# A change to a kernel

A Trainium2 kernel in raw Bass. Each change is traced through the code before it is run; then its result is given, and at the end why.

## The inputs

From the reference program:

~~~python
kernel_name = 'mk_rec_standalone_d1_rec_r8_6dc839'
~~~

The reference program's inputs, by name, type and shape:

~~~text
r_Xi: int32 [2048, 32]
L0_rec_Xv: float32 [2048, 32, 1]
L0_rec_tables: float32 [32, 6250, 64]
L0_rec_Wqkv: float32 [3, 192, 64]
L0_rec_bqkv: float32 [3, 192]
L0_rec_Wo: float32 [3, 64, 64]
L0_rec_bo: float32 [3, 64]
L0_rec_Wr: float32 [64, 64]
L0_rec_br: float32 [64]
L0_rec_gamma: float32 [64]
L0_rec_beta: float32 [64]
L0_rec_Wf: float32 [2048, 1]
L0_rec_bf: float32 [1]
L0_rec_W1: float32 [2048, 1024]
L0_rec_b1: float32 [1024]
L0_rec_W2: float32 [1024, 512]
L0_rec_b2: float32 [512]
L0_rec_Wd: float32 [512, 1]
L0_rec_bd: float32 [1]
~~~

## The kernel

This version passes the check below. Parts that the changes do not touch are left out, as marked.

~~~python
from contextlib import ExitStack
import concourse.bass as bass
from concourse import mybir
F32 = mybir.dt.float32
BF16 = mybir.dt.bfloat16
I32 = mybir.dt.int32
ALU = mybir.AluOpType
ACT = mybir.ActivationFunctionType
AX = mybir.AxisListType
B, F, V, E, H, L = 2048, 32, 6250, 64, 4, 3
HD = E // H
D1, D2 = 1024, 512
P = 128
NJ = B // P
NDG = NJ // 2
PAIRS = 16
TOK = PAIRS * F
NT = B // (2 * PAIRS)
PB = P // PAIRS
PQ = PAIRS // 4
# ... lines 21 to 27 stand in the diff
EPS = 1e-5
SCALE = 1.0 / float(HD) ** 0.5
VC = E + H
def build(nc, Xi, Xv, tables, WqkvT, bqkv, WoT, bo, WrT, br, gamma, beta, Wf, bf,
          W1, b1, W2, b2, Wd, bd, ident_in, out):
    xT_dram = nc.dram_tensor("xT_scratch", (NT, P, TOK), F32, kind="Internal").ap()
    v_dram = nc.dram_tensor("v_scratch", (2, P, TOK), F32, kind="Internal").ap()
    with ExitStack() as ctx:
        def sb(name, shape, dt=F32, to=ctx):
            return to.enter_context(nc.sbuf_tensor(name, shape, dt))
        def sem(name):
            return ctx.enter_context(nc.semaphore(name))
        bank = [ctx.enter_context(nc.psum_tensor(f"bank{i}", [P, 512], F32)) for i in range(8)]
        ident = sb("ident", [P, P])
        dnn = sb("dnn", [P, NJ])
        wd_b = sb("wd_b", [P, D2])
        misc_loaded = sem("misc_loaded")
        phase_one(nc, ctx, sb, sem, bank, ident, dnn, wd_b, misc_loaded, xT_dram,
                  Xi, Xv, tables, W1, b1, W2, b2, Wd, ident_in)
        phase_two(nc, ctx, sb, sem, bank, ident, dnn, xT_dram, v_dram,
                  WqkvT, bqkv, WoT, bo, WrT, br, gamma, beta, Wf, bf, bd, out)
def phase_one(nc, ctx, sb, sem, bank, ident, dnn, wd_b, misc_loaded, xT_dram,
              Xi, Xv, tables, W1, b1, W2, b2, Wd, ident_in):
    with ExitStack() as ph:
# ... lines 52 to 58 left out
        xi = s1("xi", [P, NJ * F], I32)
        base = s1("base", [P, NJ * F], I32)
        neg = s1("neg", [P, NJ * F], I32)
        xv = s1("xv", [P, NJ * F])
        idx = [s1(f"idx{u}", [P, 2 * F], I32) for u in range(2)]
        emb = [s1(f"emb{u}", [P, 2, F, E]) for u in range(2)]
        pairs = s1("pairs", [P, F, 2, E])
        xt = s1("xt", [P, P, F])
        et = [s1(f"et{g}", [P, KC, P]) for g in range(2)]
        turn = s1("turn", [1, 1])
# ... lines 69 to 72 left out
        logit = s1("logit", [P, 1])
# ... lines 74 to 99 left out
        def _(sp):
            sp.dma_start(xi[:], Xi.rearrange("(p j) f -> p (j f)", j=NJ)).then_inc(setup_loaded, 16)
            sp.dma_start(xv[:], Xv.rearrange("(p j) f o -> p (j f o)", j=NJ)).then_inc(setup_loaded, 16)
            sp.dma_start(ident[:], ident_in).then_inc(setup_loaded, 16)
            sp.dma_start(b1r[:], b1.rearrange("(o n) -> o n", o=1)).then_inc(w_loaded, 16)
            sp.dma_start(b2r[:], b2.rearrange("(o n) -> o n", o=1)).then_inc(w_loaded, 16)
            sp.dma_start(wd_b[:], Wd.rearrange("n o -> (n o)").partition_broadcast(P)).then_inc(w_loaded, 16)
            sp.dma_start(w1[:], W1.rearrange("(c p) n -> p c n", p=P)).then_inc(w_loaded, 16)
            sp.dma_start(w2[:], W2.rearrange("(c p) n -> p c n", p=P)).then_inc(w_loaded, 16)
            with sp.Fori(0, NDG // 2) as k:
                for u in range(2):
                    sp.wait_ge(xt_banks, 2 + 8 * (2 * k + u + 1))
                    sp.dma_start(xT_dram[bass.ds((2 * k + u) * PB, PB)].rearrange("t p c -> p t c"),
                                 xt[:, :, :].rearrange("p (t a) f -> p t (a f)", t=PB)
                                 ).then_inc(xt_stored, 16)
            sp.wait_ge(xt_stored, 16 * NDG)
        @block.gpsimd
        def _(pool):
            pool.iota(base[:], [[0, NJ], [V, F]], base=0, channel_multiplier=0).then_inc(base_ready, 1)
            pool.memset(turn[:], 0.0).then_inc(base_ready, 1)
# ... lines 120 to 122 left out
            for u in range(2):
                gather(nc, pool, u, u, idx, xi, idx_cur, emb, rows, gathered, turn, gather_turn)
            with pool.Fori(1, NDG // 2) as k:
                for u in range(2):
                    pool.wait_ge(gathered[u], 32 * F * k)
                    pool.wait_ge(emb_read, 2 * k + u - 1)
                    gather(nc, pool, 2 * k + u, u, idx, xi, idx_cur, emb, rows, gathered, turn, gather_turn)
        @block.vector
        def _(dve):
# ... lines 132 to 134 left out
            dve.tensor_scalar(neg[:], xi[:], 0.0, float(V), ALU.is_lt, ALU.mult).then_inc(idx_all, 1)
            dve.wait_ge(idx_all, 1)
            dve.tensor_tensor(neg[:], xi[:], neg[:], ALU.add).then_inc(idx_all, 1)
# ... lines 138 to 140 left out
            dve.tensor_tensor(xi[:], neg[:], base[:], ALU.add).then_inc(idx_all, 1)
            dve.wait_ge(w_loaded, 80)
            with dve.Fori(0, NDG // 2) as k:
                for u in range(2):
                    d = 2 * k + u
                    dve.wait_ge(gathered[u], 32 * F * (k + 1))
                    xvd = xv[:, bass.ds(d * 2 * F, 2 * F)].rearrange("p (n o) -> p n o", o=1)\
                        .to_broadcast([P, 2 * F, E])
                    dve.wait_ge(xt_turned, 8 * d)
                    dve.tensor_tensor(pairs[:].rearrange("p f g e -> p g f e"), emb[u][:],
                                      xvd.rearrange("p (g f) e -> p g f e", g=2), ALU.mult).then_inc(pairs_ready, 1)
                    dve.wait_ge(pairs_ready, d + 1)
                    flat = emb[u][:, :, :, :].rearrange("p g f e -> p (g f) e")
                    dve.tensor_tensor(flat, flat, xvd, ALU.mult).then_inc(emb_scaled, 1)
                    for g in range(2):
                        j = 2 * d + g
                        for c in range(4):
                            dve.wait_ge(et_turned, 4 * j + c + 1)
                            dve.tensor_copy(et[g][:, 4 * c:4 * c + 4, :],
                                            bank[2 + c % 2][:, :].rearrange("p (a b) -> p a b", a=4)
                                            ).then_inc(et_copied, 1)
                    for g in range(2):
                        j = 2 * d + g
                        for c in range(2):
                            dve.wait_ge(h1t_turned, 2 * j + c + 1)
                            dve.tensor_copy(h1t[:, 4 * c:4 * c + 4, :],
                                            bank[2 + c][:, :].rearrange("p (a b) -> p a b", a=4)
                                            ).then_inc(h1t_copied, 1)
                        dve.wait_ge(h2_relu, j + 1)
                        dve.tensor_tensor_reduce(h2w[:], h2[:], wd_b[:], 1.0, 0.0, ALU.mult, ALU.add,
                                                 logit[:]).then_inc(dnn_done, 1)
                        dve.wait_ge(dnn_done, j + 1)
                        dve.tensor_copy(dnn[:, bass.ds(j, 1)], logit[:]).then_inc(dnn_stored, 1)
                        dve.wait_ge(dnn_stored, j + 1)
        @block.scalar
        def _(act):
            act.wait_ge(ones_ready, 1)
            act.activation(h2[0:1, 0:P], ones1[:], ACT.Copy).then_inc(xt_banks, 2)
            with act.Fori(0, NDG // 2) as k:
                for u in range(2):
                    d = 2 * k + u
                    act.wait_ge(xt_stored, 16 * d)
                    for c in range(8):
                        act.wait_ge(xt_turned, 8 * d + c + 1)
                        act.activation(xt[:, :, 4 * c:4 * c + 4].rearrange("p a f -> p f a"),
                                       bank[c % 2][:, :].rearrange("p (f a) -> p f a", f=4),
                                       ACT.Copy).then_inc(xt_banks, 1)
                    for g in range(2):
                        j = 2 * d + g
                        for n in range(2):
# ... lines 191 to 193 left out
                            act.activation(h1[:, 512 * n:512 * n + 512], bank[4 + n][:, :],
                                           ACT.Relu).then_inc(h1_relu, 1)
                        act.wait_ge(h2_done, j + 1)
                        act.wait_ge(dnn_done, j)
                        act.activation(h2[:], bank[6][:, :], ACT.Relu).then_inc(h2_relu, 1)
        @block.tensor
        def _(pe):
# ... lines 201 to 203 left out
            with pe.Fori(0, NDG // 2) as k:
                for u in range(2):
                    d = 2 * k + u
                    pe.wait_ge(pairs_ready, d + 1)
                    for c in range(8):
                        pe.wait_ge(xt_banks, 8 * d + c + 1)
                        for i in range(4):
                            last = pe.transpose(bank[c % 2][:, P * i:P * i + P],
                                                pairs[:, 4 * c + i, :, :], ident[:])
                        last.then_inc(xt_turned, 1)
                    for g in range(2):
                        j = 2 * d + g
                        pe.wait_ge(emb_scaled, d + 1)
                        for c in range(4):
                            if c >= 2:
                                pe.wait_ge(et_copied, 4 * j + c - 1)
                            elif g == 1:
# ... lines 221 to 223 left out
                            for i in range(4):
                                m = 4 * c + i
                                last = pe.transpose(bank[2 + c % 2][:, P * i:P * i + P],
                                                    emb[u][:, g, 2 * m:2 * m + 2, :], ident[:])
                            last.then_inc(et_turned, 1)
                        if g == 1:
                            pe.transpose(bank[7][:, 0:P], ident[:], ident[:]).then_inc(emb_read, 1)
                    for g in range(2):
# ... lines 232 to 237 left out
                        for n in range(2):
                            cols = slice(512 * n, 512 * n + 512)
                            pe.matmul(bank[4 + n][:, :], ones1[:], b1r[:, cols], start=True, stop=False)
                            for c in range(KC):
                                last = pe.matmul(bank[4 + n][:, :], et[g][:, c, :], w1[:, c, cols],
                                                 start=False, stop=(c == KC - 1))
                            last.then_inc(h1_done, 1)
# ... lines 245 to 247 left out
                        for c in range(2):
                            for i in range(4):
                                m = 4 * c + i
                                last = pe.transpose(bank[2 + c][:, P * i:P * i + P],
                                                    h1[:, P * m:P * m + P], ident[:])
                            last.then_inc(h1t_turned, 1)
                        pe.wait_ge(h2_relu, j)
                        pe.matmul(bank[6][:, :], ones1[:], b2r[:], start=True, stop=False)
                        pe.wait_ge(h1t_copied, 2 * j + 2)
                        for c in range(KC2):
                            last = pe.matmul(bank[6][:, :], h1t[:, c, :], w2[:, c, :],
                                             start=False, stop=(c == KC2 - 1))
                        last.then_inc(h2_done, 1)
def gather(nc, pool, d, u, idx, xi, idx_cur, emb, rows, gathered, turn, gather_turn):
    pool.tensor_copy(idx[u][:], xi[:, bass.ds(d * 2 * F, 2 * F)]).then_inc(idx_cur, 1)
    pool.wait_ge(idx_cur, d + 1)
    pool.tensor_tensor(turn[:], turn[:], turn[:], ALU.mult).then_inc(gather_turn, 1)
    for g in range(2):
        for f in range(F):
            pool.indirect_dma_start(emb[u][:, g, f, :], None, rows,
                                    bass.IndirectOffsetOnAxis(idx[u][:, g * F + f:g * F + f + 1], 0)
                                    ).then_inc(gathered[u], 16)
def phase_two(nc, ctx, sb, sem, bank, ident, dnn, xT_dram, v_dram,
              WqkvT, bqkv, WoT, bo, WrT, br, gamma, beta, Wf, bf, bd, out):
    w = sb("w", [P, L, 5 * P])
# ... lines 273 to 281 stand in the diff
    wf = sb("wf", [P, F])
    bfd = sb("bfd", [P, 2])
    bias_f = sb("bias_f", [3, L, 2, 512])
    bias_t = sb("bias_t", [3, L, 2, 512])
    part = [sb(f"bias_part{i}", [3, L, 2, 512], BF16) for i in range(3)]
    bias3 = sb("bias3", [3, L, 2, 512], BF16)
    ones3 = sb("ones3", [3, P], BF16)
    mhalf = sb("mhalf", [P, 2 * PQ])
    turn = sb("turn2", [1, 1])
    x = [sb(f"x{i}", [P, TOK]) for i in range(INFLIGHT)]
# ... lines 292 to 300 stand in the diff
    smax = sb("smax", [P, 2, PAIRS])
    s = sb("s", [P, 2, PAIRS, F])
    pr = sb("pr", [P, 2, PAIRS * F])
    pt = [sb(f"pt{i}", [P, 2, PAIRS * F]) for i in range(2)]
    rden = sb("rden", [P, 2 * PQ, H])
    on = sb("on", [P, 2 * PQ, E])
    ot = sb("ot", [P, TOK])
    y = sb("y", [P, 2 * PQ, E])
    ysum = sb("ysum", [P, 2 * PQ])
    cen = sb("cen", [P, 2 * PQ, E])
    sq = sb("sq", [P, 2 * PQ, E])
    sqs = sb("sqs", [P, 2 * PQ])
    var = sb("var", [P, 2 * PQ])
    rstd = sb("rstd", [P, 2 * PQ])
    xn = sb("xn", [P, 2 * PQ, E])
# ... lines 316 to 323 stand in the diff
    x_loaded = [sem(f"x_loaded{i}") for i in range(INFLIGHT)]
    v_stored = [sem(f"v_stored{i}") for i in range(2)]
    v_loaded = [sem(f"v_loaded{i}") for i in range(2)]
    def after(b, k, per=1):
        return (b + 1) * per + BODY * per * k
    def after2(b, k, per):
        return (b // 2 + 1) * per + BODY // 2 * per * k
    def over_slots(eng, stages):
        for m in range(LEAD):
            stages(m, 0)
# ... lines 334 to 340 stand in the diff
    block = ctx.enter_context(nc.Block())
    @block.sync
    def _(sp):
        sp.wait_ge(S["consts_zeroed"], 1)
        for l in range(L):
            for g in range(2):
                rows = slice(E * g, E * g + E)
                for col, part_w in ((QC, WqkvT[l, :, 0:E]), (KCOL, WqkvT[l, :, E:2 * E]),
                                    (VR, WqkvT[l, :, 2 * E:3 * E]), (VR + P, WrT), (OC, WoT[l])):
                    sp.dma_start(w[rows, l, col + E * g:col + E * g + E], part_w).then_inc(S["consts_loaded"], 16)
                with nc.allow_non_contiguous_dma(reason="64 bias values"):
                    sp.dma_start(bq[rows, l:l + 1], bqkv[l, 0:E].rearrange("(e o) -> e o", o=1)).then_inc(S["consts_loaded"], 16)
                    sp.dma_start(bk[rows, l:l + 1], bqkv[l, E:2 * E].rearrange("(e o) -> e o", o=1)).then_inc(S["consts_loaded"], 16)
            for a in range(2):
                for g in range(2):
                    for o, src in ((0, bqkv[l, 2 * E:3 * E]), (P, br)):
                        c0 = 256 * a + o + E * g
                        sp.dma_start(bias_f[:, l, 0, c0:c0 + E], src.partition_broadcast(3)).then_inc(S["consts_loaded"], 16)
            for a in range(8):
                sp.dma_start(bias_f[:, l, 1, E * a:E * a + E], bo[l].partition_broadcast(3)).then_inc(S["consts_loaded"], 16)
        with nc.allow_non_contiguous_dma(reason="small constants"):
            for g in range(2):
                rows = slice(E * g, E * g + E)
                sp.dma_start(gam[rows, :], gamma.rearrange("(e o) -> e o", o=1)).then_inc(S["consts_loaded"], 16)
                sp.dma_start(bet[rows, :], beta.rearrange("(e o) -> e o", o=1)).then_inc(S["consts_loaded"], 16)
                sp.dma_start(wf[rows, :], Wf.rearrange("(f e) o -> e (f o)", e=E)).then_inc(S["consts_loaded"], 16)
            sp.dma_start(bfd[:, 0:1], bf.partition_broadcast(P)).then_inc(S["consts_loaded"], 16)
            sp.dma_start(bfd[:, 1:2], bd.partition_broadcast(P)).then_inc(S["consts_loaded"], 16)
        def load_x(b, k):
            i = b % INFLIGHT
            turn = b // BODY
            if k is not 0 or b >= INFLIGHT:
                sp.wait_ge(S["vr_done"], after(b - INFLIGHT, k))
            sp.dma_start(x[i][:], xT_dram[bass.ds((turn + k) * INFLIGHT + i, 1)].rearrange("t p c -> (t p) c")
                         if k is not 0 else xT_dram[turn * INFLIGHT + i]).then_inc(x_loaded[i], 16)
        def stages(m, k):
# ... lines 377 to 389 stand in the diff
                                 src[h]).then_inc(v_loaded[i], 16)
        for b in range(2):
            load_x(b, 0)
        over_slots(sp, stages)
        sp.wait_ge(S["res_step"], 3)
        sp.dma_start(out.rearrange("(p j) o -> p (j o)", j=NJ), res[:]).then_inc(S["out_stored"], 16)
        sp.wait_ge(S["out_stored"], 16)
    n_consts = 16 * (L * (2 * 7 + 8 + 8) + 6 + 2)
    @block.gpsimd
    def _(pool):
        pool.memset(w[:], 0.0).then_inc(S["consts_zeroed"], 1)
        pool.memset(mhalf[:], -0.5).then_inc(S["ones_set"], 1)
        pool.memset(turn[:], 0.0).then_inc(S["ones_set"], 1)
        pool.wait_ge(S["ones_set"], 2)
        pool.wait_ge(S["consts_ready"], 1)
# ... lines 405 to 417 stand in the diff
        over_slots(pool, stages)
    @block.scalar
# ... lines 420 to 485 stand in the diff
        for i in range(2):
            dve.memset(vbd[i][:, :, :, :], 0.0).then_inc(S["vbd_zeroed"], 1)
        dve.wait_ge(S["vbd_zeroed"], 2)
        for i in range(2):
            for h in range(H):
                last = dve.memset(vbd[i][F * h:F * h + F, :, E + h:E + h + 1, :], 1.0)
        last.then_inc(S["vbd_ready"], 1)
        dve.tensor_reduce(gmask[:], ident[:].rearrange("p (g c) -> p g c", g=2), AX.X, ALU.add).then_inc(S["bias_step"], 1)
# ... lines 494 to 503 stand in the diff
        dve.wait_ge(S["bias_step"], 8)
        dve.tensor_copy(part[1][:], bias_t[:]).then_inc(S["bias_step"], 1)
        dve.wait_ge(S["bias_step"], 9)
        dve.tensor_tensor(part[2][:], bias_t[:], part[1][:], ALU.subtract).then_inc(S["bias_step"], 1)
        dve.tensor_scalar(bias3[:], part[0][:], ident[0:3, 0:1], None, ALU.mult).then_inc(S["bias_step"], 1)
        for i in range(1, 3):
            dve.wait_ge(S["bias_step"], 10 + i)
            dve.scalar_tensor_tensor(bias3[:].rearrange("p l a c -> p (l a c)"),
                                     part[i][:].rearrange("p l a c -> p (l a c)"), ident[0:3, i:i + 1],
# ... lines 513 to 579 stand in the diff
                if n >= 1:
                    dve.wait_ge(S["ot_done"], after(n - 1, k))
                for a in range(2):
                    last = dve.reciprocal(rden[:, PQ * a:PQ * a + PQ, :],
                                          bank[6 + a][:, 0:4 * VC].rearrange("p (a c) -> p a c", a=4)[:, :, E:VC])
                last.then_inc(S["rden_ready"], 1)
                dve.wait_ge(S["rden_ready"], after(n, k))
                for a in range(2):
                    last = dve.tensor_tensor(
                        on[:, PQ * a:PQ * a + PQ, :].rearrange("p a (h d) -> p a h d", h=H),
                        bank[6 + a][:, 0:4 * VC].rearrange("p (a c) -> p a c", a=4)[:, :, 0:E]
                        .rearrange("p a (h d) -> p a h d", h=H),
# ... lines 592 to 615 stand in the diff
            dve.wait_ge(S["res_step"], i + 1)
            dve.tensor_scalar(res[:], res[:], bfd[:, i:i + 1], None, ALU.add).then_inc(S["res_step"], 1)
    @block.tensor
    def _(pe):
        pe.wait_ge(S["consts_ready"], 1)
# ... lines 621 to 682 stand in the diff
                        for g in range(2):
                            c = VC * (2 * (a % 2) + g)
                            i = 2 * pair + g
                            last = pe.matmul(bank[6 + a // 2][F * p4:F * p4 + F, c:c + VC],
                                             pt[n % 2][:, i // 16, F * (i % 16):F * (i % 16) + F],
                                             vbd[n % 2][:, p4, :, PQ * g + a], start=True, stop=True)
# ... lines 689 to 704 stand in the diff
def kernel(**inputs):
    import numpy as np
    import concourse.bacc as bacc
    from concourse.bass_utils import run_bass_kernel_spmd as run
    def n(name):
        return np.asarray(inputs["L0_rec_" + name])
    arrays = {
        "Xi": np.ascontiguousarray(inputs["r_Xi"]),
        "Xv": n("Xv"), "tables": n("tables"),
        "WqkvT": np.ascontiguousarray(n("Wqkv").transpose(0, 2, 1)),
        "bqkv": n("bqkv"),
        "WoT": np.ascontiguousarray(n("Wo").transpose(0, 2, 1)),
        "bo": n("bo"),
        "WrT": np.ascontiguousarray(n("Wr").T),
        "br": n("br"), "gamma": n("gamma"), "beta": n("beta"),
        "Wf": n("Wf"), "bf": n("bf"), "W1": n("W1"), "b1": n("b1"),
        "W2": n("W2"), "b2": n("b2"), "Wd": n("Wd"), "bd": n("bd"),
        "ident": np.eye(P, dtype=np.float32),
# ... lines 723 to 730 left out
~~~

## The check

Each version is built for the chip and then run in the instruction-level simulator with its race detector on. The run must end, and the outputs must be finite and agree with the reference within bounds. A version can fail by a data race, a semaphore race, a deadlock, NaN or inf, wrong values, a read of memory that it has not written, or a refusal by the build. The simulator fills memory that was never written with NaN and refuses most reads of bytes that still belong to an earlier tile.

## Change 1, to the kernel above

~~~diff
--- before.py
+++ after.py
@@ -21,7 +21,7 @@
 SLOTS = NT * L
 INFLIGHT = 4
 BODY = INFLIGHT * L
-LEAD = 4
+LEAD = 5
 TURNS = (SLOTS - LEAD) // BODY
 KC = F * E // P
 KC2 = D1 // P
@@ -273,9 +273,9 @@
     QC, KCOL, VR, OC = 0, P, 2 * P, 4 * P
     bq = sb("bq", [P, L])
     bk = sb("bk", [P, L])
-    bqs = sb("bqs", [P, L])
-    bkm = sb("bkm", [P, L, 2])
+    bqm = sb("bqm", [P, L, 2])
     gmask = sb("gmask", [P, 2])
+    qmask = sb("qmask", [P, 2])
     hmask = sb("hmask", [P, H])
     gam = sb("gam", [P, 1])
     bet = sb("bet", [P, 1])
@@ -292,9 +292,9 @@
     xf = sb("xf", [P, PAIRS, F])
     xw = sb("xw", [P, PAIRS, F])
     z = sb("z", [P, NT * PAIRS])
-    q = sb("q", [P, TOK])
-    qbd = [sb(f"qbd{i}", [P, PAIRS, H, F]) for i in range(2)]
-    kbd = [sb(f"kbd{i}", [P, 2, TOK]) for i in range(2)]
+    kt = sb("kt", [P, TOK])
+    qg = [sb(f"qg{i}", [P, PAIRS, 2, F]) for i in range(2)]
+    kh = [sb(f"kh{i}", [P, PAIRS, H, F]) for i in range(2)]
     v = [sb(f"v{i}", [P, E, 2, PQ]) for i in range(2)]
     vbd = [sb(f"vbd{i}", [P, 4, VC, 2 * PQ]) for i in range(2)]
     r = [sb(f"r{i}", [P, PQ, P]) for i in range(4)]
@@ -316,8 +316,8 @@
     res = sb("res", [P, NJ])
     names = """consts_zeroed consts_loaded wf_loaded ones_set bias_step consts_ready vbd_zeroed vbd_ready
         k_done q_done vr_done s_done0 s_done1 pv_done ot_done o_done xt_done
-        k_ready q_ready qbd_turn qbd_ready r_ready v_ready ot_ready x_ready
-        max_step s_sub0 s_sub1 exp_done0 exp_done1 pt_ready0 pt_ready1
+        k_ready q_ready kh_turn kh_ready r_ready v_ready ot_ready x_ready
+        max_step s_sub0 s_sub1 exp_done0 exp_done1 pt_turned0 pt_turned1 pt_ready0 pt_ready1
         rden_ready on_ready y_sum_ready y_ready ysum_ready cen_ready sq_ready sqs_ready var_ready
         rstd_ready xn_ready xw_ready z_ready att_done res_step out_stored""".split()
     S = {n: sem(n) for n in names}
@@ -334,7 +334,7 @@
         with eng.Fori(0, TURNS) as k:
             for m in range(LEAD, LEAD + BODY):
                 stages(m, k)
-        for m in range(LEAD + BODY * TURNS, SLOTS + 3):
+        for m in range(LEAD + BODY * TURNS, SLOTS + 4):
             stages(m, 0)
     def live(n):
         return 0 <= n < SLOTS
@@ -377,13 +377,14 @@
             n = m + 2
             if live(n) and (n % BODY) < INFLIGHT:
                 load_x(n, k)
-            if live(m):
-                i = m % 2
-                if m < 2:
+            if live(m - 1):
+                n = m - 1
+                i = n % 2
+                if n < 2:
                     sp.wait_ge(S["vbd_ready"], 1)
-                sp.wait_ge(S["v_ready"], after(m, k))
+                sp.wait_ge(S["v_ready"], after(n, k))
                 sp.dma_start(v_dram[i], v[i][:, :, :, :].rearrange("p e g a -> p (e g a)")).then_inc(v_stored[i], 16)
-                sp.wait_ge(v_stored[i], after2(m, k, 16))
+                sp.wait_ge(v_stored[i], after2(n, k, 16))
                 src = v_dram[i].rearrange("(a t) (h c) -> h t a c", a=4, h=H)
                 for h in range(H):
                     sp.dma_start(vbd[i][F * h:F * h + F, :, HD * h:HD * h + HD, :].rearrange("t a d c -> t a (d c)"),
@@ -405,13 +406,14 @@
         def stages(m, k):
             if live(m):
                 i = m % 2
-                pool.wait_ge(S["q_ready"], after(m, k))
+                pool.wait_ge(S["k_ready"], after(m, k))
                 if m >= 2:
                     pool.wait_ge(S["s_done1"], after(m - 2, k))
-                pool.tensor_tensor(turn[:], turn[:], turn[:], ALU.mult).then_inc(S["qbd_turn"], 1)
+                pool.tensor_tensor(turn[:], turn[:], turn[:], ALU.mult).then_inc(S["kh_turn"], 1)
                 for h in range(H):
-                    last = pool.tensor_scalar(qbd[i][:, :, h, :], q[:].rearrange("p (a f) -> p a f", f=F), hmask[:, h:h + 1], 1.0, ALU.mult, ALU.mult)
-                last.then_inc(S["qbd_ready"], 1)
+                    last = pool.tensor_scalar(kh[i][:, :, h, :], kt[:].rearrange("p (a f) -> p a f", f=F),
+                                              hmask[:, h:h + 1], 1.0, ALU.mult, ALU.mult)
+                last.then_inc(S["kh_ready"], 1)
             if live(m - 3):
                 pool.wait_ge(S["var_ready"], after(m - 3, k))
                 pool.tensor_tensor(rstd[:], var[:], mhalf[:], ALU.pow).then_inc(S["rstd_ready"], 1)
@@ -420,66 +422,73 @@
     def _(act):
         act.wait_ge(S["consts_ready"], 1)
         def stages(m, k):
+            if live(m - 1):
+                n = m - 1
+                act.wait_ge(S["vr_done"], after(n, k))
+                if n >= 2:
+                    act.wait_ge(v_stored[n % 2], after2(n - 2, k, 16))
+                    act.wait_ge(S["pv_done"], after(n - 2, k))
+                for a in range(2):
+                    last = act.activation(v[n % 2][:, :, :, 2 * a:2 * a + 2].rearrange("p e g a -> p a g e"),
+                                          bank[2 + a][:, :].rearrange("p (a c) -> p a c", a=2)[:, :, 0:P]
+                                          .rearrange("p a (g e) -> p a g e", g=2), ACT.Copy)
+                last.then_inc(S["v_ready"], 1)
+                if n >= 4:
+                    act.wait_ge(S["y_sum_ready"], after(n - 4, k))
+                for a in range(2):
+                    last = act.activation(r[n % 4][:, 2 * a:2 * a + 2, :],
+                                          bank[2 + a][:, :].rearrange("p (a c) -> p a c", a=2)[:, :, P:2 * P], ACT.Relu)
+                last.then_inc(S["r_ready"], 1)
+            if live(m - 4):
+                n = m - 4
+                act.wait_ge(S["xt_done"], after(n, k))
+                if n % BODY // INFLIGHT == L - 1:
+                    act.wait_ge(S["xw_ready"], 1 + INFLIGHT * (n // BODY + k) + n % INFLIGHT)
+                    dst = xf[:, :, :].rearrange("p a f -> p (a f)")
+                else:
+                    dst = x[n % INFLIGHT][:]
+                act.activation(dst, bank[1][:, :], ACT.Identity, bias=bet[:, 0:1], scale=gam[:, 0:1]).then_inc(S["x_ready"], 1)
+            if live(m - 1):
+                exp(m - 1, k, 0)
             if live(m - 3):
                 act.wait_ge(S["ot_done"], after(m - 3, k))
                 if m >= 4:
                     act.wait_ge(S["o_done"], after(m - 4, k))
                 act.activation(ot[:], bank[0][:, :], ACT.Copy).then_inc(S["ot_ready"], 1)
+            if live(m - 1):
+                exp(m - 1, k, 1)
             if live(m):
                 l = m % BODY // INFLIGHT
                 act.wait_ge(S["k_done"], after(m, k))
+                if m >= 1:
+                    act.wait_ge(S["kh_ready"], after(m - 1, k))
+                act.activation(kt[:], bank[1][:, :], ACT.Identity, bias=bk[:, l:l + 1]).then_inc(S["k_ready"], 1)
+                act.wait_ge(S["q_done"], after(m, k))
                 if m >= 2:
                     act.wait_ge(S["s_done1"], after(m - 2, k))
                 for g in range(2):
-                    last = act.activation(kbd[m % 2][:, g, :], bank[1][:, :], ACT.Identity,
-                                          bias=bkm[:, l, g:g + 1], scale=gmask[:, g:g + 1])
-                last.then_inc(S["k_ready"], 1)
-            if live(m - 1):
-                act.wait_ge(S["s_sub0"], after(m - 1, k))
-                if m >= 2:
-                    act.wait_ge(S["pt_ready0"], after(m - 2, k))
-                act.activation(pr[:, 0, :], s[:, 0, :, :].rearrange("p a b -> p (a b)"), ACT.Exp).then_inc(S["exp_done0"], 1)
-            if live(m):
-                act.wait_ge(S["q_done"], after(m, k))
-                if m >= 1:
-                    act.wait_ge(S["qbd_ready"], after(m - 1, k))
-                act.activation(q[:], bank[0][:, :], ACT.Identity, bias=bqs[:, l:l + 1], scale=SCALE).then_inc(S["q_ready"], 1)
-            if live(m - 1):
-                act.wait_ge(S["s_sub1"], after(m - 1, k))
-                if m >= 2:
-                    act.wait_ge(S["pt_ready1"], after(m - 2, k))
-                act.activation(pr[:, 1, :], s[:, 1, :, :].rearrange("p a b -> p (a b)"), ACT.Exp).then_inc(S["exp_done1"], 1)
+                    last = act.activation(qg[m % 2][:, :, g, :], bank[0][:, :].rearrange("p (a f) -> p a f", f=F),
+                                          ACT.Identity, bias=bqm[:, l, g:g + 1], scale=qmask[:, g:g + 1])
+                last.then_inc(S["q_ready"], 1)
+            if live(m - 1):
+                turned(m - 1, k, 0)
             if live(m - 3):
                 act.wait_ge(S["cen_ready"], after(m - 3, k))
                 if m >= 4:
                     act.wait_ge(S["sqs_ready"], after(m - 4, k))
                 act.activation(sq[:, :, :], cen[:, :, :], ACT.Square).then_inc(S["sq_ready"], 1)
-            if live(m):
-                act.wait_ge(S["vr_done"], after(m, k))
-                if m >= 4:
-                    act.wait_ge(S["y_sum_ready"], after(m - 4, k))
-                for n in range(2):
-                    last = act.activation(r[m % 4][:, 2 * n:2 * n + 2, :],
-                                          bank[2 + n][:, :].rearrange("p (a c) -> p a c", a=2)[:, :, P:2 * P], ACT.Relu)
-                last.then_inc(S["r_ready"], 1)
-            if live(m - 3):
-                n = m - 3
-                last_layer = n % BODY // INFLIGHT == L - 1
-                act.wait_ge(S["xt_done"], after(n, k))
-                if last_layer:
-                    if n >= BODY:
-                        if n % INFLIGHT == 0:
-                            act.wait_ge(S["xw_ready"], INFLIGHT * (n // BODY + k))
-                        else:
-                            act.wait_ge(S["xw_ready"], INFLIGHT * (n // BODY + k) + n % INFLIGHT)
-                    elif n % INFLIGHT:
-                        act.wait_ge(S["xw_ready"], INFLIGHT * k + n % INFLIGHT)
-                    elif k is not 0:
-                        act.wait_ge(S["xw_ready"], INFLIGHT * k)
-                    dst = xf[:, :, :].rearrange("p a f -> p (a f)")
-                else:
-                    dst = x[n % INFLIGHT][:]
-                act.activation(dst, bank[1][:, :], ACT.Identity, bias=bet[:, 0:1], scale=gam[:, 0:1]).then_inc(S["x_ready"], 1)
+            if live(m - 1):
+                turned(m - 1, k, 1)
+        def exp(n, k, a):
+            act.wait_ge(S[f"s_sub{a}"], after(n, k))
+            if n >= 1:
+                act.wait_ge(S[f"pt_turned{a}"], after(n - 1, k))
+            act.activation(pr[:, a, :], s[:, a, :, :].rearrange("p a b -> p (a b)"), ACT.Exp).then_inc(S[f"exp_done{a}"], 1)
+        def turned(n, k, a):
+            act.wait_ge(S[f"pt_turned{a}"], after(n, k))
+            if n >= 2 and a == 0:
+                act.wait_ge(S["pv_done"], after(n - 2, k))
+            act.activation(pt[n % 2][:, a, :], bank[4 + a][:, :], ACT.Copy).then_inc(S[f"pt_ready{a}"], 1)
         over_slots(act, stages)
     @block.vector
     def _(dve):
@@ -494,10 +503,11 @@
         dve.tensor_reduce(hmask[:], ident[:].rearrange("p (g h d) -> p h g d", g=2, h=H), AX.XY, ALU.add).then_inc(S["bias_step"], 1)
         dve.memset(ones3[:], 1.0).then_inc(S["bias_step"], 1)
         dve.wait_ge(S["consts_loaded"], n_consts)
-        dve.tensor_scalar(bqs[:], bq[:], SCALE, None, ALU.mult).then_inc(S["bias_step"], 1)
+        dve.wait_ge(S["bias_step"], 3)
+        dve.tensor_scalar(qmask[:], gmask[:], SCALE, None, ALU.mult).then_inc(S["bias_step"], 1)
         dve.wait_ge(S["bias_step"], 4)
         for g in range(2):
-            dve.tensor_scalar(bkm[:, :, g], bk[:], gmask[:, g:g + 1], None, ALU.mult).then_inc(S["bias_step"], 1)
+            dve.tensor_scalar(bqm[:, :, g], bq[:], qmask[:, g:g + 1], None, ALU.mult).then_inc(S["bias_step"], 1)
         dve.tensor_copy(part[0][:], bias_f[:]).then_inc(S["bias_step"], 1)
         dve.wait_ge(S["bias_step"], 7)
         dve.tensor_tensor(bias_t[:], bias_f[:], part[0][:], ALU.subtract).then_inc(S["bias_step"], 1)
@@ -513,67 +523,40 @@
                                      bias3[:].rearrange("p l a c -> p (l a c)"),
                                      ALU.mult, ALU.add).then_inc(S["bias_step"], 1)
         dve.wait_ge(S["bias_step"], 13)
+        dve.memset(xw[:], 0.0).then_inc(S["xw_ready"], 1)
+        dve.memset(rden[:], 0.0).then_inc(S["z_ready"], 1)
         dve.memset(z[:], 0.0).then_inc(S["consts_ready"], 1)
         dve.wait_ge(S["consts_ready"], 1)
+        def maximum(n, k, a):
+            dve.wait_ge(S[f"s_done{a}"], after(n, k))
+            scores = bank[4 + a][:, :].rearrange("p (a b) -> p a b", b=F)
+            dve.tensor_reduce(smax[:, a, :], scores, AX.X, ALU.max).then_inc(S["max_step"], 1)
+            dve.wait_ge(S["max_step"], after(n, k, 2) - 1 + a)
+            if n >= 1:
+                dve.wait_ge(S[f"exp_done{a}"], after(n - 1, k))
+            dve.tensor_tensor(s[:, a, :, :], scores,
+                              smax[:, a, :].rearrange("p (a o) -> p a o", o=1).to_broadcast([P, PAIRS, F]),
+                              ALU.subtract).then_inc(S[f"s_sub{a}"], 1)
+        def logit(n, k):
+            t = INFLIGHT * (n // BODY + k) + n % INFLIGHT
+            dve.wait_ge(S["x_ready"], after(n, k))
+            dve.wait_ge(S["z_ready"], t + 1)
+            dve.tensor_tensor(xw[:], xf[:], wf[:].rearrange("p (o f) -> p o f", o=1).to_broadcast([P, PAIRS, F]),
+                              ALU.mult).then_inc(S["xw_ready"], 1)
+            dve.wait_ge(S["xw_ready"], t + 2)
+            cols = bass.ds(t * PAIRS, PAIRS) if k is not 0 else slice(t * PAIRS, (t + 1) * PAIRS)
+            dve.tensor_reduce(z[:, cols], xw[:], AX.X, ALU.add).then_inc(S["z_ready"], 1)
         def stages(m, k):
-            if live(m - 1):
-                for n in range(2):
-                    dve.wait_ge(S[f"s_done{n}"], after(m - 1, k))
-                    scores = bank[4 + n][:, :].rearrange("p (a b) -> p a b", b=F)
-                    dve.tensor_reduce(smax[:, n, :], scores, AX.X, ALU.max).then_inc(S["max_step"], 1)
-                    dve.wait_ge(S["max_step"], after(m - 1, k, 2) - 1 + n)
-                    if m >= 2:
-                        dve.wait_ge(S[f"exp_done{n}"], after(m - 2, k))
-                    dve.tensor_tensor(s[:, n, :, :], scores,
-                                      smax[:, n, :].rearrange("p (a o) -> p a o", o=1).to_broadcast([P, PAIRS, F]),
-                                      ALU.subtract).then_inc(S[f"s_sub{n}"], 1)
-            if live(m - 3):
-                n = m - 3
-                dve.wait_ge(S["o_done"], after(n, k))
-                dve.wait_ge(S["r_ready"], after(n, k))
-                dve.tensor_tensor(y[:].rearrange("p a e -> p (a e)"), bank[6][:, :],
-                                  r[n % 4][:].rearrange("p a c -> p (a c)"), ALU.add).then_inc(S["y_sum_ready"], 1)
-                dve.wait_ge(S["y_sum_ready"], after(n, k))
-                dve.tensor_scalar(y[:], y[:], 0.0, None, ALU.max).then_inc(S["y_ready"], 1)
-                dve.wait_ge(S["y_ready"], after(n, k))
-                dve.tensor_reduce(ysum[:], y[:], AX.X, ALU.add).then_inc(S["ysum_ready"], 1)
-                dve.wait_ge(S["ysum_ready"], after(n, k))
-                dve.scalar_tensor_tensor(cen[:], ysum[:].rearrange("p (a o) -> p a o", o=1).to_broadcast([P, 2 * PQ, E]),
-                                         -1.0 / E, y[:], ALU.mult, ALU.add).then_inc(S["cen_ready"], 1)
-            if live(m - 1):
-                dve.wait_ge(S["exp_done0"], after(m - 1, k))
-                if m >= 3:
-                    dve.wait_ge(S["pv_done"], after(m - 3, k))
-                dve.transpose(pt[(m - 1) % 2][:, 0, :], pr[:, 0, :]).then_inc(S["pt_ready0"], 1)
-            if live(m - 3):
-                n = m - 3
-                dve.wait_ge(S["sq_ready"], after(n, k))
-                dve.tensor_reduce(sqs[:], sq[:], AX.X, ALU.add).then_inc(S["sqs_ready"], 1)
-                dve.wait_ge(S["sqs_ready"], after(n, k))
-                if n >= 1:
-                    dve.wait_ge(S["rstd_ready"], after(n - 1, k))
-                dve.tensor_scalar(var[:], sqs[:], 1.0 / E, EPS, ALU.mult, ALU.add).then_inc(S["var_ready"], 1)
-            if live(m - 1):
-                dve.wait_ge(S["exp_done1"], after(m - 1, k))
-                dve.transpose(pt[(m - 1) % 2][:, 1, :], pr[:, 1, :]).then_inc(S["pt_ready1"], 1)
-            if live(m - 3):
-                n = m - 3
+            if live(m - 4):
+                n = m - 4
                 dve.wait_ge(S["rstd_ready"], after(n, k))
                 if n >= 1:
                     dve.wait_ge(S["xt_done"], after(n - 1, k))
                 dve.tensor_tensor(xn[:], cen[:], rstd[:].rearrange("p (a o) -> p a o", o=1).to_broadcast([P, 2 * PQ, E]),
                                   ALU.mult).then_inc(S["xn_ready"], 1)
-            if live(m - 4) and (m - 4) % BODY // INFLIGHT == L - 1:
-                n = m - 4
-                t1 = INFLIGHT * (n // BODY + k) + n % INFLIGHT + 1
-                dve.wait_ge(S["x_ready"], after(n, k))
-                if n >= BODY or k is not 0 or n % INFLIGHT:
-                    dve.wait_ge(S["z_ready"], t1 - 1)
-                dve.tensor_tensor(xw[:], xf[:], wf[:].rearrange("p (o f) -> p o f", o=1).to_broadcast([P, PAIRS, F]),
-                                  ALU.mult).then_inc(S["xw_ready"], 1)
-                dve.wait_ge(S["xw_ready"], t1)
-                cols = bass.ds((t1 - 1) * PAIRS, PAIRS) if k is not 0 else slice((t1 - 1) * PAIRS, t1 * PAIRS)
-                dve.tensor_reduce(z[:, cols], xw[:], AX.X, ALU.add).then_inc(S["z_ready"], 1)
+            if live(m - 1):
+                maximum(m - 1, k, 0)
+                maximum(m - 1, k, 1)
             if live(m - 2):
                 n = m - 2
                 dve.wait_ge(S["pv_done"], after(n, k))
@@ -592,24 +575,31 @@
                         rden[:, PQ * a:PQ * a + PQ, :].rearrange("p a (h o) -> p a h o", o=1).to_broadcast([P, PQ, H, HD]),
                         ALU.mult)
                 last.then_inc(S["on_ready"], 1)
-            if live(m):
-                dve.wait_ge(S["vr_done"], after(m, k))
-                dve.wait_ge(S["r_ready"], after(m, k))
-                if m >= 2:
-                    dve.wait_ge(v_stored[m % 2], after2(m - 2, k, 16))
-                for n in range(2):
-                    last = dve.tensor_copy(v[m % 2][:, :, :, 2 * n:2 * n + 2].rearrange("p e g a -> p a g e"),
-                                           bank[2 + n][:, :].rearrange("p (a c) -> p a c", a=2)[:, :, 0:P]
-                                           .rearrange("p a (g e) -> p a g e", g=2))
-                last.then_inc(S["v_ready"], 1)
+            if live(m - 3):
+                n = m - 3
+                dve.wait_ge(S["o_done"], after(n, k))
+                dve.wait_ge(S["r_ready"], after(n, k))
+                dve.tensor_tensor(y[:].rearrange("p a e -> p (a e)"), bank[0][:, :],
+                                  r[n % 4][:].rearrange("p a c -> p (a c)"), ALU.add).then_inc(S["y_sum_ready"], 1)
+                dve.wait_ge(S["y_sum_ready"], after(n, k))
+                dve.tensor_scalar(y[:], y[:], 0.0, None, ALU.max).then_inc(S["y_ready"], 1)
+                dve.wait_ge(S["y_ready"], after(n, k))
+                dve.tensor_reduce(ysum[:], y[:], AX.X, ALU.add).then_inc(S["ysum_ready"], 1)
+                dve.wait_ge(S["ysum_ready"], after(n, k))
+                dve.scalar_tensor_tensor(cen[:], ysum[:].rearrange("p (a o) -> p a o", o=1).to_broadcast([P, 2 * PQ, E]),
+                                         -1.0 / E, y[:], ALU.mult, ALU.add).then_inc(S["cen_ready"], 1)
+            if live(m - 5) and (m - 5) % BODY // INFLIGHT == L - 1:
+                logit(m - 5, k)
+            if live(m - 3):
+                n = m - 3
+                dve.wait_ge(S["sq_ready"], after(n, k))
+                dve.tensor_reduce(sqs[:], sq[:], AX.X, ALU.add).then_inc(S["sqs_ready"], 1)
+                dve.wait_ge(S["sqs_ready"], after(n, k))
+                if n >= 1:
+                    dve.wait_ge(S["rstd_ready"], after(n - 1, k))
+                dve.tensor_scalar(var[:], sqs[:], 1.0 / E, EPS, ALU.mult, ALU.add).then_inc(S["var_ready"], 1)
         over_slots(dve, stages)
-        n = SLOTS - 1
-        dve.wait_ge(S["x_ready"], n + 1)
-        dve.wait_ge(S["z_ready"], NT - 1)
-        dve.tensor_tensor(xw[:], xf[:], wf[:].rearrange("p (o f) -> p o f", o=1).to_broadcast([P, PAIRS, F]),
-                          ALU.mult).then_inc(S["xw_ready"], 1)
-        dve.wait_ge(S["xw_ready"], NT)
-        dve.tensor_reduce(z[:, (NT - 1) * PAIRS:NT * PAIRS], xw[:], AX.X, ALU.add).then_inc(S["z_ready"], 1)
+        logit(SLOTS - 1, 0)
         dve.wait_ge(S["att_done"], 1)
         dve.tensor_tensor(res[:], bank[2][:, 0:NJ], dnn[:], ALU.add).then_inc(S["res_step"], 1)
         for i in range(2):
@@ -621,62 +611,43 @@
         def stages(m, k):
             if live(m - 1):
                 n = m - 1
-                pe.wait_ge(S["qbd_ready"], after(n, k))
-                pe.wait_ge(S["k_ready"], after(n, k))
+                pe.wait_ge(S["q_ready"], after(n, k))
+                pe.wait_ge(S["kh_ready"], after(n, k))
                 for a in range(2):
                     if n >= 1:
-                        pe.wait_ge(S[f"s_sub{a}"], after(n - 1, k))
+                        pe.wait_ge(S[f"pt_ready{a}"], after(n - 1, k))
                     for i in range(8):
-                        c = F * (8 * a + i)
-                        last = pe.matmul(bank[4 + a][:, 64 * i:64 * i + 64], qbd[n % 2][:, 8 * a + i, :, :],
-                                         kbd[n % 2][:, :, c:c + F], start=True, stop=True)
+                        pair = 8 * a + i
+                        last = pe.matmul(bank[4 + a][E * (i % 2):E * (i % 2) + E, P * (i // 2):P * (i // 2) + P],
+                                         qg[n % 2][:, pair, :, :], kh[n % 2][:, pair, :, :], start=True, stop=True)
                     last.then_inc(S[f"s_done{a}"], 1)
+            if live(m - 4):
+                n = m - 4
+                pe.wait_ge(S["xn_ready"], after(n, k))
+                if m - 1 < SLOTS:
+                    pe.wait_ge(S["k_ready"], after(m - 1, k))
+                elif n >= 1:
+                    pe.wait_ge(S["x_ready"], after(n - 1, k))
+                for a in range(PQ):
+                    last = pe.transpose(bank[1][:, P * a:P * a + P], xn[:, 2 * a:2 * a + 2, :], ident[:])
+                last.then_inc(S["xt_done"], 1)
             if live(m - 3):
                 n = m - 3
                 pe.wait_ge(S["on_ready"], after(n, k))
-                if n >= 0 and live(m - 1):
+                if m - 1 < SLOTS:
                     pe.wait_ge(S["q_ready"], after(m - 1, k))
+                else:
+                    pe.wait_ge(S["y_sum_ready"], after(n - 1, k))
                 for a in range(PQ):
                     last = pe.transpose(bank[0][:, P * a:P * a + P], on[:, 2 * a:2 * a + 2, :], ident[:])
                 last.then_inc(S["ot_done"], 1)
-            if live(m):
-                l = m % BODY // INFLIGHT
-                xs = x[m % INFLIGHT]
-                if l == 0:
-                    pe.wait_ge(x_loaded[m % INFLIGHT], 16 * (m // BODY + 1 + k))
-                if m >= 4:
-                    pe.wait_ge(S["x_ready"], after(m - 4, k))
-                pe.matmul(bank[1][:, :], w[:, l, KCOL:KCOL + P], xs[:], start=True, stop=True).then_inc(S["k_done"], 1)
-            if live(m - 3):
-                n = m - 3
-                ln = n % BODY // INFLIGHT
-                pe.wait_ge(S["ot_ready"], after(n, k))
-                for a in range(PQ):
-                    pe.matmul(bank[6][:, P * a:P * a + P], ones3[:], bias3[:, ln, 1, P * a:P * a + P],
-                              start=True, stop=False)
-                    last = pe.matmul(bank[6][:, P * a:P * a + P], ot[:, P * a:P * a + P], w[:, ln, OC:OC + P],
-                                     start=False, stop=True)
-                last.then_inc(S["o_done"], 1)
-            if live(m):
-                pe.matmul(bank[0][:, :], w[:, l, QC:QC + P], xs[:], start=True, stop=True).then_inc(S["q_done"], 1)
-                if m >= 1:
-                    pe.wait_ge(S["v_ready"], after(m - 1, k))
-                    pe.wait_ge(S["r_ready"], after(m - 1, k))
-                for n in range(2):
-                    for a in range(2):
-                        c = P * (2 * n + a)
-                        pe.matmul(bank[2 + n][:, 256 * a:256 * a + 256], ones3[:],
-                                  bias3[:, l, 0, 256 * a:256 * a + 256], start=True, stop=False)
-                        last = pe.matmul(bank[2 + n][:, 256 * a:256 * a + 256], xs[:, c:c + P],
-                                         w[:, l, VR:VR + 256], start=False, stop=True)
-                last.then_inc(S["vr_done"], 1)
             if live(m - 2):
                 n = m - 2
                 pe.wait_ge(S["pt_ready0"], after(n, k))
                 pe.wait_ge(S["pt_ready1"], after(n, k))
                 pe.wait_ge(v_loaded[n % 2], after2(n, k, 64))
                 if n >= 1:
-                    pe.wait_ge(S["y_sum_ready"], after(n - 1, k))
+                    pe.wait_ge(S["on_ready"], after(n - 1, k))
                 for a in range(PQ):
                     for p4 in range(4):
                         pair = 4 * a + p4
@@ -689,16 +660,49 @@
                 last.then_inc(S["pv_done"], 1)
             if live(m - 3):
                 n = m - 3
-                pe.wait_ge(S["xn_ready"], after(n, k))
-                if live(m):
-                    pe.wait_ge(S["k_ready"], after(m, k))
-                elif n >= 1:
-                    pe.wait_ge(S["x_ready"], after(n - 1, k))
+                ln = n % BODY // INFLIGHT
+                pe.wait_ge(S["ot_ready"], after(n, k))
                 for a in range(PQ):
-                    last = pe.transpose(bank[1][:, P * a:P * a + P], xn[:, 2 * a:2 * a + 2, :], ident[:])
-                last.then_inc(S["xt_done"], 1)
+                    pe.matmul(bank[0][:, P * a:P * a + P], ones3[:], bias3[:, ln, 1, P * a:P * a + P],
+                              start=True, stop=False)
+                    last = pe.matmul(bank[0][:, P * a:P * a + P], ot[:, P * a:P * a + P], w[:, ln, OC:OC + P],
+                                     start=False, stop=True)
+                last.then_inc(S["o_done"], 1)
+            if live(m):
+                l = m % BODY // INFLIGHT
+                xs = x[m % INFLIGHT]
+                if l == 0:
+                    pe.wait_ge(x_loaded[m % INFLIGHT], 16 * (m // BODY + 1 + k))
+                if m >= 4:
+                    pe.wait_ge(S["x_ready"], after(m - 4, k))
+                elif m >= 1:
+                    pe.wait_ge(S["k_ready"], after(m - 1, k))
+                pe.matmul(bank[1][:, :], w[:, l, KCOL:KCOL + P], xs[:], start=True, stop=True).then_inc(S["k_done"], 1)
+                if m >= 3:
+                    pe.wait_ge(S["y_sum_ready"], after(m - 3, k))
+                elif m >= 1:
+                    pe.wait_ge(S["q_ready"], after(m - 1, k))
+                pe.matmul(bank[0][:, :], w[:, l, QC:QC + P], xs[:], start=True, stop=True).then_inc(S["q_done"], 1)
+            if live(m - 1):
+                n = m - 1
+                for a in range(2):
+                    pe.wait_ge(S[f"exp_done{a}"], after(n, k))
+                    for i in range(4):
+                        last = pe.transpose(bank[4 + a][:, P * i:P * i + P], pr[:, a, P * i:P * i + P], ident[:])
+                    last.then_inc(S[f"pt_turned{a}"], 1)
+            if live(m):
+                if m >= 1:
+                    pe.wait_ge(S["r_ready"], after(m - 1, k))
+                for n in range(2):
+                    for a in range(2):
+                        c = P * (2 * n + a)
+                        pe.matmul(bank[2 + n][:, 256 * a:256 * a + 256], ones3[:],
+                                  bias3[:, l, 0, 256 * a:256 * a + 256], start=True, stop=False)
+                        last = pe.matmul(bank[2 + n][:, 256 * a:256 * a + 256], xs[:, c:c + P],
+                                         w[:, l, VR:VR + 256], start=False, stop=True)
+                last.then_inc(S["vr_done"], 1)
         over_slots(pe, stages)
-        pe.wait_ge(S["z_ready"], NT)
+        pe.wait_ge(S["z_ready"], NT + 1)
         for d in range(NDG):
             last = pe.matmul(bank[2][:, 2 * d:2 * d + 2], z[:, P * d:P * d + P], gmask[:], start=True, stop=True)
         last.then_inc(S["att_done"], 1)
~~~

### Trace

1. Hunks in order.
- `LEAD` 4→5, so `TURNS = (SLOTS - LEAD) // BODY`.
- `bqs`, `bkm` give way to `bqm`, `qmask`.
- `q`, `qbd`, `kbd` give way to `kt`, `qg`, `kh`.
- Semaphores: `kh_*`, `pt_turned0/1`.
- The tail runs to `SLOTS + 4`.
- Sync: the v store moves to slot m-1.
- Pool: builds `kh` from `kt`.
- Scalar: v copy, r, x write, exp, ot, kt, qg, pt copies.
- Vector: constants, `maximum`, `logit`, reordered stages.
- Tensor: scores in 64-row halves, pr transposed on PE into banks 4/5, ot and o both in bank 0, xt in bank 1.

2. Loop sizes. NT = 2048/32 = 64, SLOTS = 192, BODY = 12. TURNS = 187//12 = 15. Peeled m = 0..4, body m = 5..16 for k = 0..14, tail m = 185..195. Old: 188//12 = 15, tail from 184. The deepest use is `live(m - 5)`; `logit` at m = 195 covers n = 190, and n = 191 comes from `logit(SLOTS - 1, 0)`. In the body m-5 = 0..11, so no negative n occurs. Guards such as `m >= 4` all hold from m = 5, so the peeled form and the loop agree. With m = 5, n = m-5 = 0 has layer 0. Inside the body, `n >= 1` for n = m-4 = 1 holds, and the waits on n-1 are correct.

3. Guards at the loop's smallest values: `v_ready` n = m-1 = 4 satisfies `n >= 4`; pv uses n-2 = 2. In `load_x`, n = m+2 with m = 5..16 gives 7..18; n%12 < 4 gives 12..15. Peeled m = 0..4 loads 2..6, of which 2, 3 are live; slots 0, 1 come earlier. At b = 12, `turn` = 1, `after(8, k)` is vr_done of slot 8. Index (1+k)*4+i is right. Tail m = 185: n = 187, 187%12 = 7. Slots 180..183 load at k = 14, b = 12..15. Good.
But x[i] is overwritten by load once vr_done(b-4), while the layer-2 x write goes to `xf`, so x[i] is last read by vr matmuls of slot b-4. Closed.

4. Could `after2` fail with parity? `after2(n, k, 16)` = (n//2+1)*16 + 96k. For n = 4 this is 48, the third use of slot 0. Closed. `v_loaded` gives 64 per use, waited as such.

5. Setup counts on Vector. `bias_step`: gmask 1, hmask 2, ones3 3, wait 3, qmask 4, wait 4, two bqm 6, part0 7, wait 7. Bias_t follows as 8 and the wait 8 is met; the later counts stand. `consts_ready` increments once, after `xw` and `z_ready` memsets. `rden` memset gives `z_ready` 1, the z memset gives `consts_ready`. logit t = 0 waits `z_ready` >= 1 and then `xw_ready` >= 2 after its own write: memset 1 + 1. The final wait `NT + 1` = 65 fits 1 + 64. Scalar's `xw_ready` wait for t: 1 + t, so xf of t-1 was read. Closed. bqm, qmask and bk readers on Scalar wait `consts_ready`, which Vector increments after earlier Vector completions were waited for by `bias_step` 13; bqm counts 5, 6 are inside that. The xw memset is not in the wait, but its first touch is ordered: Scalar never touches xw and logit waits `z_ready`; xw WAW for t = 0 has only the `z_ready` >= 1 of the `rden` memset, which follows the xw memset on the same queue.

6. Is xw memset to logit t = 0 ordered? Scalar waits `xw_ready` >= 1 before x_ready of slot 8, and `logit` waits `x_ready` after(8). That closes it. `rden` memset against the reciprocal: z_ready wait comes at m = 13, while the reciprocal is at m = 2. Both are on Vector. Vector is strict FIFO, and `consts_ready` is waited for on the z memset that follows it. FIFO completion covers it.

7. Scores. lhsT = `qg[:, pair, :, :]` is 128 × 64 (g, f); rhs = `kh[:, pair, :, :]` is 128 × (h, f) = 128 columns. Output: 64 rows at partition 0 or 64, columns 128·(i//2). So partition = 64(i%2) + 32g + fq; column = 128(i//2) + 32h + fk. qg is masked to group g, so the product sums only group g's rows, masked to head h by `kh`. hmask sums over g, thus covers both groups. Bias for kt is added before masking; q bias is masked and scaled by `bqm`. The maximum over b = F works on [P, 16, 32], 16 = (i//2, h). The softmax is per (block, row), and the sum is over keys.

8. Transpose of pr. Block ib = i//2 of half a: [128 partitions (i%2, g, fq), columns (h, fk)] turned to [(h, fk), (i%2, g, fq)] at column 128·ib. So pt column = 128·(i//2) + 64·(i%2) + 32g + fq = 64i + 32g + fq. The PV reader: i = 2*pair+g, `pt[:, i // 16, F * (i % 16):...]` = half pair//8, column 32(2(pair%8)+g) = 64(pair%8)+32g. It matches; contraction rows (h, t) match `vbd[F*h..]`. Good.

9. Banks 4/5: scores(n) waits `pt_ready{a}`(n-1), after the Scalar copy. The pr transpose into bank 4+a waits `exp_done{a}`(n), which follows `s_sub`, Vector's last read of the scores. maximum waits `exp_done`(n-1) before rewriting s. exp waits `pt_turned`(n-1), the last read of pr. Closed. `pt` rewrite waits `pv_done`(n-2) for a = 0; half 1 follows on the same queue.

10. Bank 0: q(m) is read by Scalar's qg (q_ready); ot(m-3) waits q_ready(m-1), and Scalar's ot copy precedes `o` by ot_ready; o is read by y_sum. q(m) waits y_sum(m-3), just emitted at this slot. Does ot(m-3) follow q(m-1)? PE order at slot m: ot, PV, o, then q(m). Yes. In the tail, m-1 >= 192: ot waits y_sum(n-1), n = 190. For m = 192, q_ready(191) is waited instead, and q(191) itself waited y_sum(188). Closed.

11. Bank 1: k(m) is read by kt (k_ready), xt(m-4) is written after k_ready(m-1), x written by Scalar (x_ready(m-4)), then k(m). k(m) waits x_ready(m-4), which follows k_ready(m-1). Closed. In the tail m = 193: waits x_ready(188), in order with previous xt. At m = 192 k_ready(191) is waited. Closed.

12. Banks 2/3: vr(m) waits r_ready(m-1); Scalar issues v then r on its in-order queue, and r_ready fires at the last. Bank 6/7: PV(n) waits on_ready(n-1), the last reader. The old y read of bank 6 moved to bank 0. Final bank 2 matmul waits z_ready 65, far after r_ready(191). Closed.

13. Removed wait: v rewriting. Scalar's v(n) waits v_stored(n-2) and pv_done(n-2). The DMA into vbd waits v_ready(n), which implies pv_done(n-2), so the vbd reads are done. v_dram[i] rewritten while v_loaded(n-2) may run: pv_done(n-2) waited `v_loaded` 64. Closed.

14. Pool: kh[i] waits k_ready(m), s_done1(m-2). kt rewritten by Scalar after kh_ready(m-1). qg waits s_done1(m-2). `rstd` on Pool at m-3 waits var_ready(m-3); overwriting rstd needs xn(m-4) read.

15. Does anything order rstd(n) after xn(n-1)? At slot m Vector issues xn(m-4) first, then var(m-3) later, so var_ready implies xn by queue. `cen`(m-3) is rewritten after xn(m-4) on Vector, and `sq` of n-1 was read by sqs(n-1) via rstd. Does `cen_ready` order Scalar's earlier sq read? y chain for n: cen(n) follows sqs(n-1), which waited sq_ready(n-1). Closed. xn waits xt_done(n-1).

16. Deadlock, slot m in steady state. PE: scores(m-1) needs q_ready(m-1), kh_ready(m-1), pt_ready(m-2): all from slot m-1 Scalar and Pool. xt(m-4) needs xn(m-4), first on Vector, needing rstd(m-4) at Pool slot m-1. ot(m-3) needs on(m-3), Vector slot m-1. PV(m-2) needs pt_ready(m-2) and v_loaded(m-2) (sync slot m-1), on_ready(m-3). o(m-3) needs ot_ready: Scalar reaches it after v/r(m-1), x(m-4) and exp0(m-1).

17. Scalar's earlier waits: vr_done(m-1) from PE slot m-1; pv_done(m-3), y_sum(m-5); xt_done(m-4) emitted before; s_sub0(m-1) on Vector after xn(m-4), needing s_done0 and exp_done(m-2). Then ot. exp1 similarly. k(m) needs x_ready(m-4). q(m) needs y_sum(m-3): Vector reaches y after `on`(m-2), needing pv_done(m-2), emitted before o, and ot_done(m-3). Fine. `logit(m-5)` needs x_ready(m-5). Scalar kt needs k_done(m), qg q_done(m); turned needs pt_turned, emitted after q(m). turned0 precedes sq, which Vector's sqs awaits; no cycle.
Pool slot m: k_ready(m) then kh, then rstd(m-3) on var_ready(m-3). Scalar kt(m) needs kh_ready(m-1). No cycle. Sync at slot m waits v_stored(m-1); `load_x(m+2)` waits vr_done(m-2). No cycle.

18. Pool rewriting `rstd` and `kh` are different cores' lanes only by own partitions. Growth: `kh` 2×8 KiB and `qg` 2×4 KiB replace `qbd` 2×8 and `kbd` 2×4; `kt` replaces `q`. Net neutral.

19. Transposing NaN or unwritten PSUM: score outputs cover both 64-row halves and all 512 columns, as i = 0..7 hits 4 blocks × 2. Row start 64 with 64 columns is a legal column tile.
Do the halves clash through `has_written`? Each uses quadrants 0-1 or 2-3 and `start=True, stop=True` alone, so nothing accumulates. The o group: bias start then accumulate per column block, sequentially, no interleave.

20. x write with `xs` readers: x(m-4) is written after xt_done(m-4), and vr(m-4) read x[i]; PE completes in order before xt. The `y` of slot n against the sq chain and `r[n%4]` rewritten on y_sum(n-4): closed. Early k: slots 1..3 wait k_ready(m-1), and q waits q_ready(m-1). Slot 3 q waits y_sum(0), where ot(0) waited q_ready(2): closed. `if k is not 0` with a Fori value remains as before.

21. Weighing: no failing line appears. The riskiest access is bank 0's sharing by q, ot and o; `pe.wait_ge(S["y_sum_ready"], after(m - 3, k))` and the q_ready and ot_ready waits close it. Remaining doubt lies in ordering that rests on same-queue FIFO, such as the `rden` memset and setup. The forecast is a pass.

Verdict before the run: it passes the check (chance of passing: 77 in 100).

### Result

The version deadlocked.

~~~text
DeadlockException: Deadlock detected!
simulate(): machine quiescent with 30 timeline(s) still parked — deadlock:
  Core 0: ACT waits for DVE, DVE waits for PE, PE waits for ACT.
  The program has branches, so an instruction said to be still to come may never run.
  Core 0: ACT is stuck at I-2877 (Activation, kernel.py:450): xw_ready (Sem171) is 1 and must be >=
~~~

## Trying a fix

The message parks ACT on `xw_ready`, which is 1; the required value is cut off. Only the `xw` memset has counted. Scalar asks for `1 + t` before it writes `xf`: slot 8 (t = 0) passes on 1, slot 9 needs 2, from `logit(8)`. At m = 13 Scalar reaches x(9) before its `ot` copy of slot 10. Vector reaches `logit(8)` only after y(10), which waits `o_done`; PE's o(10) waits `ot_ready` of slot 10. This closes the printed ACT, DVE, PE ring. Change 1 set it off by placing `logit(m - 5, k)` after the y stage while x(m-4) precedes `ot` on Scalar. A repair must issue the logit before Vector's `o_done` wait. Moving it directly before the y stage does so and leaves Scalar's order alone.

~~~diff
--- before.py
+++ after.py
@@ -576,4 +576,6 @@
                         ALU.mult)
                 last.then_inc(S["on_ready"], 1)
+            if live(m - 5) and (m - 5) % BODY // INFLIGHT == L - 1:
+                logit(m - 5, k)
             if live(m - 3):
                 n = m - 3
@@ -589,6 +591,4 @@
                 dve.scalar_tensor_tensor(cen[:], ysum[:].rearrange("p (a o) -> p a o", o=1).to_broadcast([P, 2 * PQ, E]),
                                          -1.0 / E, y[:], ALU.mult, ALU.add).then_inc(S["cen_ready"], 1)
-            if live(m - 5) and (m - 5) % BODY // INFLIGHT == L - 1:
-                logit(m - 5, k)
             if live(m - 3):
                 n = m - 3
~~~

At m = 13 the logit needs x(8), written in Scalar's slot 12. The Vector stages before it need scores(12), PV(11) and ot(10), none of which waits for x(9). The same order holds in the tail, where the logit after the loop still serves slot 191. All counts and buffers are unchanged. The remaining risk is a fault after m = 13 that the deadlock hid, such as a race in a loop turn or wrong values; the traced waits make that unlikely. Chance of passing: 86 in 100.

The patched version passed the check.

The run confirms that this place for `logit` ends the ring and that no later fault fails the check; it was not run on a chip. The patch cures the fault. It gives up the logit's place between `cen_ready` and the `sq_ready` wait. "A repair must issue the logit before Vector's `o_done` wait" is too strong: moving Scalar's x write after its `ot` copy would also open the ring.

## Why change 1 failed

An engine works through its stream in order, so a wait can only be met if its increment does not depend on work queued behind that wait. In the earlier kernel the x write and its wait on the previous logit product stood at the end of Scalar's stage, after ot.

A chip would hang too: the Trainium skill (PSUM page) makes ScalarE and VectorE queues strict FIFO, and its hang page names unsatisfiable waits.

The trace in hindsight. Step 17 went wrong. It listed Scalar's waits before ot and gave the x write only `xt_done`, omitting the `xw_ready` wait beside it. It then passed `logit(m-5)` with "needs x_ready(m-5)", looking at what logit needs and not at who needs logit.

Step 5 had the count, "xf of t-1 was read. Closed", but never placed that read in a slot. Its remark that the first `xw` rewrite "has only the `z_ready` >= 1" was also wrong, though harmless: `logit` first waits for `x_ready` of slot 8, which comes after Scalar's wait for `xw_ready` >= 1, as step 6 says. Step 21 therefore had no ground for its pass.

Step 6's "FIFO completion covers it" is not part of the fault. The `rden` memset and the reciprocal both write `rden`, and between them Vector waits for `consts_ready`, which the later `z` memset counts. The patched version keeps these lines and passed with the race detector on.

To carry over. When a software-pipelined kernel's stages are reordered, check for each wait in which slot its increment is issued and what stands before it on that engine's queue; a right count with one buffer can still close a ring within the slot.
